# A change to a kernel

A Trainium2 kernel in raw Bass. Each change is traced through the code before it is run; then its result is given, and at the end why.

## The kernel

This version passes the check below. Parts that the changes do not touch are left out, as marked.

~~~python
from contextlib import ExitStack
import numpy as np
import concourse.bass as bass
from concourse import mybir
F32 = mybir.dt.float32
BF16 = mybir.dt.bfloat16
U16 = mybir.dt.uint16
I32 = mybir.dt.int32
U32 = mybir.dt.uint32
ALU = mybir.AluOpType
ACT = mybir.ActivationFunctionType
AX = mybir.AxisListType
# ... lines 13 to 20 left out
def _layout():
    at = 0
# ... lines 23 to 31 left out
    ]:
        COLS[name] = (at, n)
        at += n
    return at
# ... lines 36 to 40 left out
    def wait_ge(self, sem, value):
        if value > self.known.get(sem.name, 0):
            self.known[sem.name] = value
            self.eng.wait_ge(sem, value)
class Steps:
    def __init__(self, sem):
        self.sem, self.now = sem, 0
# ... lines 48 to 51 left out
def bc(ap, axis, shape):
    return ap.unsqueeze(axis).broadcast_to(shape)
def lanes(pieces, gap):
    order = {}
    for engine in ("PE", "DVE", "ACT", "POOL", "SP"):
        rows = [(at[engine] + gap * b, k, name, b) for k, (name, at) in enumerate(pieces) if engine in at for b in range(B)]
# ... lines 58 to 86 left out
    for engine, text in texts.items():
# ... lines 88 to 234 left out
UNITS = {"l0a_n": 1, "l0_q": 1, "l0_kv": 1, "l0_st": 1, "l0_sc0": 2, "l0_sc1": 2, "l0_o": 1, "l0_pj": 1,
         "g0_up": 2, "g3_up": 2, "m1_up": 2,
# ... lines 237 to 245 left out
FILL = (ORDER0["PE"] + ORDER1["PE"] + [("m1_up", e) for e in range(NEXP)]
        + ORDER2["PE"] + [("g3_up", s) for s in range(SLOTS[3])])
LN = ("l0a_n", "l0f_n", "l1a_n", "l1f_n", "l2a_n", "l2f_n", "l3a_n", "l3f_n")
XT_READ = {"l0a_n": ("l0_q", "l0_kv"), "l0f_n": ("l0t_r",), "l1a_n": ("l1_q", "l1_kv"), "l1f_n": ("l1t_r",), "l2a_n": ("l2_q", "l2_v"),
           "l2f_n": ("l2f_0", "l2f_1", "l2f_2"), "l3a_n": ("l3_q", "l3_lat"), "l3f_n": ("l3t_r",)}
LNSET = {"l0a_n": (0, 0), "l1a_n": (0, B), "l2a_n": (0, 2 * B), "l0f_n": (1, 0), "l1f_n": (1, B), "l2f_n": (1, 2 * B),
         "l3a_n": (2, 0), "l3f_n": (3, 0)}
TAIL0 = {"l0f_n": 0, "l1f_n": B, "l3f_n": 2 * B}
def ln_at(key):
    k, first = LNSET[key[0]]
    return k, first + key[1]
def tail_no(name, b):
    return TAIL0[name] + b
def count_units():
    out, at, uses = {}, {3: 0, 4: 0}, [0] * 4
    for name, b in FILL:
        ring = 4 if name[:2] == "l0" else 3
        for k in range(UNITS.get(name, 0)):
            u = at[ring] % ring
            out[name, b, k] = (u, uses[u])
            at[ring] += 1
            uses[u] += 1
    return out
UNIT = count_units()
SEMS = (["bar", "cst_in", "later_in", "zero0", "zero1", "zero3", "w1_in", "f2_in", "b2_in", "rows_in", "out_done",
         "pe_step", "dve_step", "act_step", "pool_step", "hb_clear",
         "bias_done", "stk0", "stk1", "max_row0", "max_row1",
         "pv0", "pv1", "og_out0", "og_out1",
         "logits_on", "hot", "tsub", "texp", "slots", "scatter0", "scatter1", "y0_in", "y1_in", "mixed",
         "tab", "pattern", "g_half", "gx0", "gx1", "gx2", "gx3", "gw0", "gw1", "gw2", "gw3", "turned", "gT", "g_act", "g_down", "g_y", "g_tok",
         "y_out0", "y_out1", "y_out2", "y_out3", "rope", "tanh", "padded", "q1_neg", "k1_neg", "q1_exp", "k1_exp", "q1_in", "q1_on", "k1_on",
         "mx0", "mx1", "m_tok", "y1_rows", "m_turn", "mT", "m_down", "m_out0", "m_out1", "m_y"]
        + [f"{n}{k}" for n in ("stats", "rstd", "xn_done") for k in range(4)]
        + [f"{n}{k}" for n in ("hi", "rest", "mid", "low", "max_hi", "max_mid", "max_low") for k in range(2)]
        + [f"x_in{b}" for b in range(8)] + [f"filled{u}" for u in range(4)] + [f"drained{u}" for u in range(4)])
def build(nc, inp, out):
    with ExitStack() as ctx:
        def sb(name, shape, dt=F32):
            return ctx.enter_context(nc.sbuf_tensor(name, shape, dt))
        PE, V, A, G, S = nc.tensor, nc.vector, nc.scalar, nc.gpsimd, nc.sync
        sem = {n: ctx.enter_context(nc.semaphore(n)) for n in SEMS}
# ... lines 287 to 296 left out
        XT = sb("XT", [128, 2, 576])
# ... lines 298 to 306 left out
        MW = sb("MW", [128, 8192])
# ... lines 308 to 317 left out
        tc4 = sb("tc4", [128, 4, D])
        oT4 = sb("oT4", [128, 4, D])
        hb2 = sb("hb2", [128, 3, T])
        mx = [sb(f"mx{i}", [128, 2, 8, 4]) for i in range(2)]
        rden = sb("rden", [128, 4 * H])
        cb = sb("cb", [128, 864], BF16)
        rt = sb("rt", [128, 1024])
        xr = [sb(f"xr{i}", [128, 4, 132]) for i in range(3)]
        hota = sb("hota", [128, NT, 8])
        gate = sb("gate", [128, NT])
        sidu = sb("sidu", [128, NT], U32)
        gidu = sb("gidu", [128, NT], U32)
        run = sb("run", [128, 8])
        tab = sb("tab", [128, 3, 23])
# ... lines 332 to 337 stand in the diff
        ps = ctx.enter_context(nc.psum_tensor("ps", [128, 8, 512], F32))
        def w(name):
            o, n = COLS[name]
            return W[:, o:o + n]
        ident = w("ident")
        identb = cb[:, 0:128]
        def dram(name, shape):
            return nc.dram_tensor(name, shape, F32, kind="Internal").ap()
        xs = {0: dram("xs0", (4 * 4096 + TS, 132)), 1: dram("xs1", (8192, 132)), 3: dram("xs3", (8 * 4096 + TS, 132))}
        ys = {0: dram("ys0", (4097 + 8 * 128, 128)), 1: dram("ys1", (4097 + 8 * 128, 128)), 3: out}
        IDC, NOBODY = 128, 65536.0
        zf = hb2[:, :, :].rearrange("p j t -> p (j t)")
        def zero_pieces():
            rows = []
# ... lines 352 to 360 left out
        def unit(key, k=0):
            u, n = UNIT[key[0], key[1], k]
            return u, n, ps[:, 2 * u:2 * u + 2, :].rearrange("p a n -> p (a n)")
        def after(key, k=0):
# ... lines 365 to 402 left out
        kvms = [rt[:, 144 * k:144 * k + 144] for k in range(4)]
        vflat = [Vp[k][:, :, :, :].rearrange("p c h e -> p (c h e)") for k in range(2)]
        q1 = [qf[k][:, :] for k in range(2)] + [vflat[k][:, 0:512] for k in range(2)]
        k1 = ktok + [vflat[k][:, 512:1024].rearrange("p (t d) -> p t d", t=4) for k in range(2)]
        l1v = [spl[i][:, :, :].rearrange("p k t -> p (k t)").bitcast(F32)[:, 0:516].rearrange("p (t n) -> p t n", t=4) for i in range(2)]
        l1v += [vflat[k][:, 1024:1540].rearrange("p (t n) -> p t n", t=4) for k in range(2)]
        yg1 = hb2[:, 0, :].rearrange("p (t d) -> p t d", t=4)
        rdens = [rden[:, 16 * k:16 * k + 16] for k in range(4)]
        mw1 = MW[:, 0:4096].rearrange("p (e f) -> p e f", e=8)
        mw2 = MW[:, 4096:8192].rearrange("p (c d) -> p c d", c=32)
        f2o = COLS["l0_kv"][0]
        f2 = W[:, f2o:f2o + 1152]
        b2v = XT[:, :, :].rearrange("p a t -> p (a t)")[:, 0:1024]
        hts1 = [vflat[k].rearrange("p (j t) -> p j t", j=4) for k in range(2)]
        room1 = tco[:, :, :, :].rearrange("p a t d -> p (a t d)")
        xst1 = [room1[:, 528 * k:528 * k + 528].rearrange("p (u d) -> p u d", u=4) for k in range(2)]
        tok1 = [gidu[:, 4 * x:4 * x + 4] for x in range(NEXP)]
        xsT1 = [tmpA[:, 1024 + 512 * k:1536 + 512 * k] for k in range(2)]
        ysb1 = [qf[k][:, :].rearrange("p (u d) -> p u d", u=4) for k in range(2)]
        P2 = [MW[:, 4096 + 2048 * k:6144 + 2048 * k] for k in range(2)]
        P3 = [MW[:, 2048 * k:2048 * k + 2048] for k in range(2)]
        opb = [[tmpA[:, 1024 * l + 512 * k:1024 * l + 512 * k + 512].rearrange("p (g q) -> p g q", g=4) for k in range(2)] for l in range(2)]
        tcs = [tco[:, 2 * l, :, :] for l in range(2)]
        ots = [tco[:, 2 * l + 1, :, :] for l in range(2)]
        eye64 = cb[:, 128:192]
        mM = cb[:, 192:480].rearrange("p (v k) -> p v k", v=3)
        mE = cb[:, 480:864].rearrange("p (v k) -> p v k", v=3)
        QORD, KORD = [0, 0, 0, 1, 1, 2], [0, 1, 2, 0, 1, 0]
        STACK = [224, 224]
        def col(h):
            return 1024 * (h // 8) + 512 * (h % 2), h % 8 // 2
        rope_t = rt[:, 0:512]
# ... lines 435 to 461 left out
        def pe_program(e):
            e = Seat(e)
            bars = 0
            def barrier():
                nonlocal bars
                bars += 1
                PE.drain().then_inc(sem["bar"], 1)
                e.wait_ge(sem["bar"], 5 * bars)
# ... lines 470 to 532 left out
            for name, b in ORDER0["PE"]:
# ... lines 534 to 561 left out
                elif name in ("l0_sc0", "l0_sc1"):
# ... lines 563 to 567 left out
                    for pp in range(2):
                        for c in range(2):
                            at = 128 * (2 * r + pp) + 64 * c
                            for g in range(4):
                                u, n, p = unit((name, b), g // 2)
                                o = 512 * (g % 2) + 256 * pp
                                m = PE.matmul(p[64 * c:64 * c + 64, o:o + 256], l0_kt[i][32 * g:32 * g + 32, at:at + 64],
                                              l0_qm[i][32 * g:32 * g + 32, :, at:at + 64], start=True, stop=True,
# ... lines 576 to 612 left out
            def g0_turn(s):
                e.wait_ge(gx[s % 4], 16 * (s // 4 + 1))
                e.wait_ge(sem["gT"], s)
                for v in range(2):
                    m = PE.transpose(ps[:, 6, 128 * v:128 * v + 128], xst0[s % 4][:, v, 0:128], ident)
# ... lines 618 to 631 left out
            def g0_down(s):
# ... lines 633 to 636 left out
                for v in range(2):
                    for j in range(4):
                        at = 256 * v + 128 * (j // 2)
                        m = PE.matmul(ps[:, 7, at:at + 128], h[:, j, 128 * v:128 * v + 128], wt_[:, 1024 + 128 * j:1152 + 128 * j],
# ... lines 641 to 691 left out
                        m = PE.matmul(p[:, 128 * t:128 * t + 128], oT4[:, t, :], w("l1_proj"), start=True, stop=True)
                    m.then_inc(filled[u], 1)
                elif name == "l1t_r":
                    route(1, b)
                elif name == "l1t_c":
                    count(1, b)
            barrier()
            def m_turn(x):
                e.wait_ge(mxs[x % 2], 16 * (x // 2 + 1))
                e.wait_ge(sem["mT"], x)
                for v in range(4):
                    m = PE.transpose(ps[:, 6, 128 * v:128 * v + 128], xst1[x % 2][:, v, 0:128], ident)
                m.then_inc(sem["m_turn"], 1)
# ... lines 705 to 716 stand in the diff
                    m_turn(x + 1)
                e.wait_ge(sem["mT"], x + 1)
                for k in range(2):
                    u, n, p = unit(("m1_up", x), k)
                    e.wait_ge(drained[u], n)
                    for jj in range(2):
                        j = 2 * k + jj
                        m = PE.matmul(p[:, 512 * jj:512 * jj + 512], mw1[:, x, 128 * j:128 * j + 128], xsT1[x % 2], start=True, stop=True)
                    m.then_inc(filled[u], 1)
                if x > 0:
                    m_down(x - 1)
            m_down(NEXP - 1)
            barrier()
            for name, b in ORDER2["PE"]:
# ... lines 731 to 748 left out
                elif name[:4] == "l2_m":
                    t = int(name[4])
                    for half in range(2):
                        u, n, p = unit((name, b), half)
                        e.wait_ge(drained[u], n)
                        for r in range(4):
                            v = 0 if t == 0 and r == 0 else (2 if t == 3 and r == 3 else 1)
                            for k in range(2):
                                PE.matmul(p[32 * r:32 * r + 32, 512 * k:512 * k + 384], eye64[64 * k:64 * k + 64, 0:32],
                                          bc(mM[64 * k:64 * k + 64, v, :], 1, [64, 4, 96]), start=True, stop=False,
                                          tile_position=(64 * k, 32 * r), skip_group_check=True)
                        e.wait_ge(stk[0], STACK[0] * (b + 1))
                        for s in range(4):
                            for r in range(4):
                                at = 128 * t + 32 * r
                                for k in range(2):
                                    m = PE.matmul(p[32 * r:32 * r + 32, 512 * k + 96 * s:512 * k + 96 * s + 96],
                                                  Q2[64 * k:64 * k + 64, 4 * half + s, at:at + 32], K2[64 * k:64 * k + 64, 4 * half + s, at:at + 96],
# ... lines 767 to 770 left out
                elif name[:4] == "l2_e":
                    t = int(name[4])
                    for half in range(2):
                        u, n, p = unit((name, b), half)
                        e.wait_ge(drained[u], n)
                        for c in range(2):
                            v = 0 if 2 * t + c == 0 else (2 if 2 * t + c == 7 else 1)
                            for k in range(2):
                                PE.matmul(p[:, 512 * k + 256 * c:512 * k + 256 * c + 256], mE[64 * k:64 * k + 64, v, :],
                                          bc(eye64[64 * k:64 * k + 64, :], 1, [64, 4, 64]), start=(c == 0), stop=False,
                                          tile_position=(64 * k, 0), skip_group_check=True)
                        e.wait_ge(max_row[0], 96 * (b + 1))
                        for c in range(2):
                            at = 128 * t + 64 * c
                            for s in range(4):
                                for k in range(2):
                                    o = 512 * k + 256 * c + 64 * s
                                    m = PE.matmul(p[:, o:o + 64], K2[64 * k:64 * k + 64, 4 * half + s, at:at + 128], Q2[64 * k:64 * k + 64, 4 * half + s, at:at + 64],
                                                  start=False, stop=True, tile_position=(64 * k, 0), skip_group_check=True)
                        m.then_inc(filled[u], 1)
                elif name[:4] == "l2_o":
# ... lines 792 to 797 left out
                    for c in range(2):
                        for h in range(H):
                            g, j = h // 4, h % 4
                            at = 128 * g + 64 * c
                            o = col(h)[0] + 256 * c + 64 * col(h)[1]
                            m = PE.matmul(ps[32 * j:32 * j + 16, 6, at:at + 64], Vp[0][:, 2 * t + c, h, :], P2[t % 2][:, o:o + 64],
# ... lines 804 to 871 left out
                elif name[:4] == "l3_b":
# ... lines 873 to 880 left out
                    for h in range(H):
                        g, j = h // 4, h % 4
                        m = PE.matmul(ps[32 * j:32 * j + 16, 7, 128 * g:128 * g + 128], Vp[1][:, 4 * i + kt, h, :],
# ... lines 884 to 891 left out
            def grouped3():
                wts, hts, xst, xsT, ysb = gviews(3)
                NS, s0 = SLOTS[3], SLOT0[3]
                def turn_x(s):
                    e.wait_ge(gx[s % 4], 16 * (RING0[3][s % 4] + s // 4 + 1))
                    e.wait_ge(sem["gT"], s0 + s)
                    for v in range(2):
                        m = PE.transpose(ps[:, 6, 128 * v:128 * v + 128], xst[s % 4][:, v, 0:128], ident)
                    m.then_inc(sem["turned"], 1)
                def down(s):
# ... lines 902 to 905 left out
                    for v in range(2):
                        for j in range(4):
                            m = PE.matmul(ps[:, 7, 256 * v:256 * v + 128], h[:, j, 128 * v:128 * v + 128], wt_[:, 512 + 128 * j:640 + 128 * j],
# ... lines 909 to 928 left out
        def dve_program(e):
# ... lines 930 to 932 left out
            def barrier():
                nonlocal bars
                bars += 1
                V.drain().then_inc(sem["bar"], 1)
                e.wait_ge(sem["bar"], 5 * bars)
# ... lines 938 to 982 left out
            def best(L, b):
# ... lines 984 to 993 left out
                own.end(V.tensor_tensor(out=t0, in0=src, in1=bc(top, 2, [128, 4, E]), op=ALU.is_equal))
                settled()
                own.end(V.tensor_tensor(out=t0, in0=t0, in1=bc(w("first")[:, 0:E], 1, [128, 4, E]), op=ALU.mult))
# ... lines 997 to 999 left out
                V.tensor_tensor(out=hot, in0=t0, in1=bc(r2, 2, [128, 4, E]), op=ALU.is_equal).then_inc(sem["hot"], 1)
            def weights(L, b):
# ... lines 1002 to 1009 left out
                if L == 0:
# ... lines 1011 to 1024 left out
                    own.end(V.tensor_tensor(out=d, in0=d, in1=bc(rs[:, 2, :], 2, [128, 4, 4]), op=ALU.mult))
# ... lines 1026 to 1032 left out
                else:
                    V.tensor_tensor(out=rb[:, 1, :, :], in0=lg[:, :, 0:8], in1=bc(rs[:, 0, :], 2, [128, 4, 8]),
# ... lines 1035 to 1065 left out
            def index(L, b):
# ... lines 1067 to 1074 left out
                if L == 1:
                    kp = rb[:, 6, :, :]
                    own.end(V.tensor_tensor(out=kp, in0=v, in1=bc(w("lim"), 1, [128, 4, 8]), op=ALU.is_lt))
# ... lines 1078 to 1118 left out
            def tables0():
                NS, NB = SLOTS[0], 4 * B
# ... lines 1121 to 1126 left out
                own.end(V.tensor_tensor(out=four(cnt), in0=runs0, in1=bc(w("run0"), 1, [128, B, 4]), op=ALU.subtract))
# ... lines 1128 to 1130 left out
                own.end(V.tensor_tensor(out=cmp, in0=bc(cnt, 2, [128, NB, 16]), in1=bc(w("kk"), 1, [128, NB, 16]), op=ALU.is_gt))
# ... lines 1132 to 1142 left out
                own.end(V.tensor_tensor(out=big, in0=bc(sl, 2, [128, NS, NB]), in1=bc(end, 1, [128, NS, NB]), op=ALU.is_ge))
# ... lines 1144 to 1146 left out
                own.end(V.scalar_tensor_tensor(out=four(val), in0=bc(w("eid")[:, 0:4], 1, [128, B, 4]), scalar=4096.0, in1=four(val),
# ... lines 1148 to 1151 left out
                own.end(V.tensor_tensor(out=big, in0=big, in1=bc(step, 1, [128, NS, NB]), op=ALU.mult))
                settled()
                at, es = tab[:, 0, 0:NS], tab[:, 1, 0:NS]
                own.end(V.tensor_reduce(out=at, in_=big, axis=AX.X, op=ALU.add))
                settled()
                own.end(V.scalar_tensor_tensor(out=at, in0=sl, scalar=float(TS), in1=at, op0=ALU.mult, op1=ALU.add))
                settled()
                own.end(V.tensor_scalar(out=at, in0=at, scalar1=val[:, 0:1], scalar2=4.0 * 4096, op0=ALU.add, op1=ALU.min))
                settled()
                own.end(V.tensor_copy(row_at[:, 0, 0:NS], at))
                own.end(V.tensor_scalar(out=at, in0=at, scalar1=1.0 / 4096, scalar2=None, op0=ALU.mult))
                settled()
                three = flat[:, 0:3 * NS].rearrange("p (s n) -> p s n", s=NS)
                own.end(V.tensor_tensor(out=three, in0=bc(at, 2, [128, NS, 3]), in1=bc(w("eid")[:, 1:4], 1, [128, NS, 3]), op=ALU.is_ge))
# ... lines 1166 to 1169 left out
            def tables3():
                E, NS = 8, 23
# ... lines 1172 to 1181 left out
                own.end(V.tensor_tensor(out=cmp, in0=bc(cnt, 2, [128, E, 16]), in1=bc(w("kk"), 1, [128, E, 16]), op=ALU.is_gt))
# ... lines 1183 to 1191 left out
                own.end(V.tensor_tensor(out=big, in0=bc(sl, 2, [128, NS, E]), in1=bc(end, 1, [128, NS, E]), op=ALU.is_ge))
# ... lines 1193 to 1197 left out
                own.end(V.tensor_tensor(out=big, in0=bc(es, 2, [128, NS, E]), in1=bc(w("eid")[:, 0:E], 1, [128, NS, E]), op=ALU.is_equal))
                settled()
                b2 = f(512, NS * E).rearrange("p (s e) -> p s e", s=NS)
                own.end(V.tensor_tensor(out=b2, in0=big, in1=bc(sta, 1, [128, NS, E]), op=ALU.mult))
# ... lines 1202 to 1212 left out
            own.end(V.memset(npow[:, :], -0.5))
            own.end(V.memset(XT[:, :, :], 0.0))
            settled()
            own.end(V.memset(ps[:, :, :], 0.0))
# ... lines 1217 to 1220 left out
            for name, b in ORDER0["DVE"]:
# ... lines 1222 to 1227 left out
                elif name == "l0_kv":
# ... lines 1229 to 1233 left out
                    V.tensor_tensor(out=ktok[i], in0=pv[:, :, 0:128], in1=bc(w("l0_bkv")[:, 0:128], 1, [128, 4, 128]), op=ALU.add)
                    for j in range(4):
                        m = V.tensor_tensor(out=vpad[i][:, :, :, j, 8 * j:8 * j + 8],
                                            in0=pv[:, :, 128:256].rearrange("p t (g j e) -> p t g j e", g=4, j=4)[:, :, :, j, :],
                                            in1=bc(w("l0_bkv")[:, 128:256].rearrange("p (g j e) -> p g j e", g=4, j=4)[:, :, j, :], 1, [128, 4, 4, 8]),
                                            op=ALU.add)
                    m.then_inc(drained[u], 1)
                elif name in ("l0_sc0", "l0_sc1"):
# ... lines 1242 to 1244 left out
                    for half in range(2):
                        u, n, p = unit((name, b), half)
                        e.wait_ge(filled[u], n + 1)
                        V.tensor_tensor(out=l0_P(i, r, half).rearrange("p (h q) -> p h q", h=16), in0=p.rearrange("p (h q) -> p h q", h=16),
                                        in1=bc(w("causal64"), 1, [128, 16, 64]), op=ALU.mult).then_inc(drained[u], 1)
# ... lines 1250 to 1271 left out
            def g0_down(s):
                y, x_ = ysb0[s % 4], xst0[s % 4]
                e.wait_ge(sem["g_half"], s + 1)
                for v in range(2):
                    m = V.scalar_tensor_tensor(out=y[:, v, :], in0=ps[:, 7, 256 * v + 128:256 * v + 256], scalar=x_[:, v, 130:131],
# ... lines 1277 to 1283 left out
            for name, b in ORDER1["DVE"]:
# ... lines 1285 to 1308 left out
                elif name == "l1_kv":
# ... lines 1310 to 1315 left out
                    V.tensor_tensor(out=k1[i], in0=pv[:, :, 0:128], in1=bc(w("l1_bkv")[:, 0:128], 1, [128, 4, 128]), op=ALU.add)
                    V.tensor_tensor(out=l1v[i][:, :, 0:128], in0=pv[:, :, 128:256], in1=bc(w("l1_bkv")[:, 128:256], 1, [128, 4, 128]),
# ... lines 1318 to 1321 left out
                elif name == "l1_st":
# ... lines 1323 to 1326 left out
                    V.tensor_tensor(out=kvms[i][:, 0:128].rearrange("p (h e) -> p h e", h=H), in0=p[:, 0:128].rearrange("p (h e) -> p h e", h=H),
                                    in1=bc(w("hmask_nat"), 2, [128, H, 8]), op=ALU.mult)
                    V.tensor_scalar(out=kvms[i][:, 128:144], in0=w("hmask_nat"), scalar1=p[:, 128:129], scalar2=None,
                                    op0=ALU.mult).then_inc(drained[u], 1)
                elif name == "l1_o":
# ... lines 1332 to 1341 left out
                    V.tensor_tensor(out=tc4[:, :, :].rearrange("p t (h e) -> p t h e", h=H), in0=pv[:, :, 0:128].rearrange("p t (h e) -> p t h e", h=H),
                                    in1=bc(rd, 3, [128, 4, H, 8]), op=ALU.mult).then_inc(drained[u], 1)
                elif name == "l1_pj":
                    x_at[b] = (sem["bias_done"], B + b + 1)
                    add_x4((name, b), b)
                elif name[:2] == "l1":
                    tail(1, name, b)
            barrier()
            def m_turn(x):
                if x > 1:
                    for k in range(2):
                        e.wait_ge(filled_of(("m1_up", x - 2), k), after(("m1_up", x - 2), k))
                e.wait_ge(sem["m_turn"], x + 1)
                V.tensor_copy(xsT1[x % 2], ps[:, 6, :]).then_inc(sem["mT"], 1)
                e.wait_ge(mxs[x % 2], 16 * (x // 2 + 1))
                V.tensor_tensor(out=tok1[x], in0=xst1[x % 2][:, :, IDC], in1=w("trow")[:, 4 * (x % 2):4 * (x % 2) + 4],
                                op=ALU.min).then_inc(sem["m_tok"], 1)
# ... lines 1359 to 1367 stand in the diff
                    m_turn(x + 1)
                if x > 0:
                    m_down(x - 1)
            m_down(NEXP - 1)
            barrier()
            for i in range(2):
                V.memset(XT[:, i, 0:32], 0.0).then_inc(sem["padded"], 1)
                V.memset(XT[:, i, 544:576], 0.0).then_inc(sem["padded"], 1)
                V.memset(Vp[i][:, :, :, 8:9], 1.0).then_inc(sem["padded"], 1)
            start_run("run3", 8)
            def rope(key, dst, scale):
                u, n, p = unit(key)
                no = 2 * key[1] + (1 if key[0] == "l3_k" else 0)
                e.wait_ge(low[1], 2 * key[1])
# ... lines 1382 to 1386 left out
            def out_t(key, l, t):
# ... lines 1388 to 1396 left out
                V.tensor_tensor(out=tcs[l][:, t, :].rearrange("p (h e) -> p h e", h=H), in0=pv[:, :, 0:8], in1=bc(rdens[k], 2, [128, H, 8]),
# ... lines 1398 to 1456 left out
            def grouped3():
                wts, hts, xst, xsT, ysb = gviews(3)
                NS, s0 = SLOTS[3], SLOT0[3]
                def turn_x(s):
# ... lines 1461 to 1464 left out
                    V.tensor_copy(xsT[s % 2], ps[:, 6, 0:256]).then_inc(sem["gT"], 1)
                def down(s):
# ... lines 1467 to 1472 left out
                    for v in range(2):
                        own.end(V.tensor_tensor(out=y[:, v, :], in0=ps[:, 7, 256 * v:256 * v + 128], in1=wt_[:, 1028:1156], op=ALU.add))
# ... lines 1475 to 1488 left out
        def act_program(e):
            e = Seat(e)
            bars = 0
            def barrier():
                nonlocal bars
                bars += 1
                A.drain().then_inc(sem["bar"], 1)
                e.wait_ge(sem["bar"], 5 * bars)
            def xt_copy(key):
# ... lines 1498 to 1504 left out
                A.copy(xt_cols(key), p[:, 0:512]).then_inc(drained[u], 1)
            def ln_norm(key):
# ... lines 1507 to 1511 left out
                for t in range(4):
                    m = A.activation(dst[:, t, 0:128], X[:, 4 * b + t, :], ACT.Identity, bias=rst[:, k, 2, t:t + 1], scale=rst[:, k, 1, t:t + 1])
                m.then_inc(xn_done[k], 1)
            def split1(key, l, ready, value):
# ... lines 1516 to 1520 left out
                for j in range(2):
                    A.copy(spls[l][j][:, 0, :], qks[l][j]).then_inc(hi[l], 1)
            def split2(key, l):
                b = key[1]
                for j in range(2):
                    e.wait_ge(rest[l], 2 * b + j + 1)
                    A.copy(spls[l][j][:, 1, :], qks[l][j]).then_inc(mid[l], 1)
            barrier()
            for name, b in ORDER0["ACT"]:
# ... lines 1530 to 1532 left out
                elif name == "l0_q":
# ... lines 1534 to 1537 left out
                    for j in range(4):
                        A.activation(l0_qm[i][:, j, :], p[:, 0:512], ACT.Identity, bias=w("l0_bqj")[:, j:j + 1], scale=w("jmask")[:, j:j + 1])
                    A.activation(qf[i][:, :], p[:, 0:512], ACT.Identity, bias=w("l0_bq"))
                    A.activation(l0_kt[i], p[:, 512:1024], ACT.Identity, bias=w("l0_bk")).then_inc(drained[u], 1)
                elif name == "l0_o":
# ... lines 1543 to 1546 left out
                    A.copy(l0_oT[i].rearrange("p (t c q) -> p c t q", t=4, c=2),
                           p.rearrange("p (c n) -> p c n", c=2)[:, :, 0:256].rearrange("p c (t q) -> p c t q", t=4)).then_inc(drained[u], 1)
                elif name == "l0t_r":
                    u, n, p = unit((name, b))
                    e.wait_ge(drained[u], n + 1)
                    A.activation(lgs[b % 2][:, :, :], lgs[b % 2][:, :, :], ACT.Sigmoid).then_inc(sem["logits_on"], 1)
            barrier()
            def g0_turn(s):
# ... lines 1555 to 1558 left out
                A.copy(xsT0[s % 2], ps[:, 6, 0:256]).then_inc(sem["gT"], 1)
            def g0_up(s):
                if s > 1:
                    e.wait_ge(sem["g_down"], s - 1)
                for k in range(2):
                    u, n, p = unit(("g0_up", s), k)
                    e.wait_ge(filled[u], n + 1)
                    A.activation(hts0[s % 2][:, 2 * k:2 * k + 2, :].rearrange("p j t -> p (j t)"), p[:, 0:512], ACT.Tanh,
                                 scale=0.5).then_inc(sem["g_act"], 1)
            def g0_down(s):
# ... lines 1569 to 1572 left out
                for v in range(2):
                    m = A.activation(y[:, v, :], ps[:, 7, 256 * v:256 * v + 128], ACT.Identity, scale=x_[:, v, 129:130])
                m.then_inc(sem["g_half"], 1)
            for name, b in ORDER1["ACT"]:
# ... lines 1577 to 1587 left out
                elif name == "l1_q":
# ... lines 1589 to 1592 left out
                    A.activation(q1[i], p[:, 0:512], ACT.Identity, bias=w("l1_bq")).then_inc(drained[u], 1)
                elif name in ("l1_qe", "l1_ke"):
# ... lines 1595 to 1598 left out
                    e.wait_ge(sem["q1_on" if j == 0 else "k1_on"], b)
                    A.activation(rr[j][:, :], src, ACT.Relu, scale=-1.0).then_inc(sem["q1_neg" if j == 0 else "k1_neg"], 1)
                    e.wait_ge(sem["q1_neg" if j == 0 else "k1_neg"], b + 1)
                    A.activation(rr[j][:, :], rr[j][:, :], ACT.Exp, scale=-1.0).then_inc(sem["q1_exp" if j == 0 else "k1_exp"], 1)
                elif name == "l1_tr":
                    u, n, p = unit((name, b))
                    if b > 0:
                        e.wait_ge(filled_of(("l1_pj", b - 1)), after(("l1_pj", b - 1)))
                    e.wait_ge(filled[u], n + 1)
                    A.copy(oT4[:, :, :].rearrange("p t d -> p (t d)"), p[:, 0:512]).then_inc(drained[u], 1)
                elif name == "l1t_w":
                    d = rbs[b % 2][:, 1, :, :]
                    e.wait_ge(sem["tsub"], b + 1)
                    A.activation(d, d, ACT.Exp).then_inc(sem["texp"], 1)
# ... lines 1613 to 1619 stand in the diff
                    for jj in range(2):
                        j = 2 * k + jj
                        m = A.activation(hts1[x % 2][:, j, :], p[:, 512 * jj:512 * jj + 512], ACT.Relu, bias=w("l1_b1")[:, 4 * x + j:4 * x + j + 1])
                    m.then_inc(drained[u], 1)
            barrier()
            for name, b in ORDER2["ACT"]:
                i = b % 2
                if name in LN:
                    xt_copy((name, b))
                elif name == "l2_q":
                    u, n, p = unit((name, b))
                    e.wait_ge(low[0], 2 * b)
                    e.wait_ge(filled[u], n + 1)
                    A.activation(qf[0][:, :], p[:, 0:512], ACT.Identity, scale=ATT_SCALE)
                    A.copy(kf[:, :], p[:, 512:1024]).then_inc(drained[u], 1)
# ... lines 1635 to 1640 left out
                elif name == "l2_v":
# ... lines 1642 to 1645 left out
                    for c in range(8):
                        m = A.copy(Vp[0][:, c, :, 0:8], p[:, 128 * c:128 * c + 128].rearrange("p (h e) -> p h e", h=H))
                    m.then_inc(drained[u], 1)
                elif name == "l3_v":
# ... lines 1650 to 1653 left out
                    for t in range(4):
                        m = A.copy(Vp[1][:, 4 * i + t, :, 0:8], p[:, 128 * t:128 * t + 128].rearrange("p (h e) -> p h e", h=H))
                    m.then_inc(drained[u], 1)
                elif name[:4] == "l2_e":
# ... lines 1658 to 1660 left out
                    for half in range(2):
                        u, n, p = unit((name, b), half)
                        e.wait_ge(filled[u], n + 1)
                        A.activation(P2[t % 2][:, 1024 * half:1024 * half + 1024], p, ACT.Exp).then_inc(drained[u], 1)
                elif name[:4] == "l3_e":
# ... lines 1666 to 1668 left out
                    for half in range(2):
                        u, n, p = unit((name, b), half)
                        e.wait_ge(filled[u], n + 1)
                        A.activation(P3[k % 2][:, 1024 * half:1024 * half + 1024], p, ACT.Exp).then_inc(drained[u], 1)
                elif name[:4] == "l2_o":
# ... lines 1674 to 1678 left out
                    A.copy(opb[0][t % 2].rearrange("p g q -> p (g q)"), ps[:, 6, :]).then_inc(og_out[0], 1)
                elif name[:4] == "l3_b" and BLK3[int(name[4])][0] == BLK3[int(name[4])][1]:
# ... lines 1681 to 1685 left out
                    A.copy(opb[1][t % 2].rearrange("p g q -> p (g q)"), ps[:, 7, :]).then_inc(og_out[1], 1)
                elif name in ("l2_u", "l3_u"):
# ... lines 1688 to 1693 left out
                    A.copy(ots[l][:, :, :].rearrange("p t d -> p (t d)"), p[:, 0:512]).then_inc(drained[u], 1)
                elif name in ("l2f_0", "l2f_1", "l2f_2"):
# ... lines 1696 to 1699 left out
                    if b:
                        e.wait_ge(filled_of(("l2f_o", b - 1)), after(("l2f_o", b - 1)))
                    e.wait_ge(filled[u], n + 1)
                    A.activation(hb2[:, j, :], p[:, 0:512], ACT.Tanh, scale=0.5).then_inc(sem["tanh"], 1)
                elif name == "l3_lat":
                    u, n, p = unit((name, b))
                    if b:
                        for reader in ("l3_k", "l3_v"):
                            e.wait_ge(filled_of((reader, b - 1)), after((reader, b - 1)))
                    e.wait_ge(filled[u], n + 1)
                    A.copy(lat, p[0:64, 0:512]).then_inc(drained[u], 1)
                elif name == "l3t_w":
                    d = rbs[0][:, 1, :, :]
# ... lines 1713 to 1718 stand in the diff
                NS, s0 = SLOTS[3], SLOT0[3]
                for s in range(NS):
                    if s > 1:
                        e.wait_ge(sem["g_down"], s0 + s - 1)
                    h, wt_ = hts[s % 2], wts[s % 4]
                    e.wait_ge(gw[s % 4], 16 * (RING0[3][s % 4] + s // 4 + 1))
                    for k in range(2):
                        u, n, p = unit(("g3_up", s), k)
                        e.wait_ge(filled[u], n + 1)
                        for jj in range(2):
                            j = 2 * k + jj
                            m = A.activation(h[:, j, :], p[:, 256 * jj:256 * jj + 256], ACT.Gelu, bias=wt_[:, 1024 + j:1025 + j])
                        m.then_inc(drained[u], 1)
            grouped3()
        def pool_program(e):
            e = Seat(e)
            own = Steps(sem["pool_step"])
            bars = 0
# ... lines 1737 to 1743 stand in the diff
                e.wait_ge(stats[k], no + 1)
                e.wait_ge(xn_done[k], no)
                own.end(G.tensor_scalar(out=rst[:, k, 0, :], in0=bmv[:, k, :, 1], scalar1=1e-5, scalar2=None, op0=ALU.add))
                e.wait_ge(own.sem, own.now)
                if key[0][:2] != "l1":
                    G.tensor_tensor(out=rst[:, k, 1, :], in0=rst[:, k, 0, :], in1=npow[:, :], op=ALU.pow).then_inc(rstd_on[k], 1)
                    return
                own.end(G.tensor_tensor(out=rst[:, k, 1, :], in0=rst[:, k, 0, :], in1=npow[:, :], op=ALU.pow))
                own.end(G.tensor_scalar(out=rst[:, k, 2, :], in0=bmv[:, k, :, 0], scalar1=-1.0, scalar2=None, op0=ALU.mult))
                e.wait_ge(own.sem, own.now)
                G.tensor_tensor(out=rst[:, k, 2, :], in0=rst[:, k, 2, :], in1=rst[:, k, 1, :], op=ALU.mult).then_inc(rstd_on[k], 1)
            def add_bias(key, name):
                b = key[1]
                k, no = ln_at(key)
                e.wait_ge(xn_done[k], no + 1)
                G.tensor_tensor(out=X[:, 4 * b:4 * b + 4, :], in0=X[:, 4 * b:4 * b + 4, :], in1=bc(w(name), 1, [128, 4, 128]),
                                op=ALU.add).then_inc(sem["bias_done"], 1)
            def split1(key, l, ready, value):
                b = key[1]
                e.wait_ge(ready, value)
                for j in range(2):
                    e.wait_ge(hi[l], 2 * b + j + 1)
                    G.tensor_tensor(out=qks[l][j], in0=qks[l][j], in1=spls[l][j][:, 0, :], op=ALU.subtract).then_inc(rest[l], 1)
            def split2(key, l):
                b = key[1]
                for j in range(2):
                    e.wait_ge(rest[l], 2 * b + j + 1)
                    e.wait_ge(mid[l], 2 * b + j + 1)
                    G.tensor_tensor(out=spls[l][j][:, 2, :], in0=qks[l][j], in1=spls[l][j][:, 1, :], op=ALU.subtract).then_inc(low[l], 1)
            def split_max(key, l):
# ... lines 1774 to 1782 left out
                G.tensor_copy(msp[l][:, 0, :], mv).then_inc(max_hi[l], 1)
                e.wait_ge(max_hi[l], 2 * no + 1)
                G.tensor_tensor(out=mv, in0=mv, in1=msp[l][:, 0, :], op=ALU.subtract).then_inc(max_hi[l], 1)
                e.wait_ge(max_hi[l], 2 * no + 2)
                G.tensor_copy(msp[l][:, 1, :], mv).then_inc(max_mid[l], 1)
                e.wait_ge(max_mid[l], no + 1)
                G.tensor_tensor(out=msp[l][:, 2, :], in0=mv, in1=msp[l][:, 1, :], op=ALU.subtract).then_inc(max_low[l], 1)
            def scatter(L, b):
# ... lines 1791 to 1795 left out
                for t in range(4):
                    G.indirect_dma_start(out=xs[L], out_offset=bass.IndirectOffsetOnAxis(ap=sidu[:, 4 * b + t:4 * b + t + 1], axis=0),
                                         in_=src[:, t, :], in_offset=None).then_inc(scat[n % 2], 16)
            own.end(G.memset(zf, 0.0))
            for i in range(2):
                G.memset(Vp[i][:, :, :, :], 0.0)
            e.wait_ge(own.sem, own.now)
            G.memset(zf[:, 0:1056].rearrange("p (r d) -> p r d", r=8)[:, :, IDC:IDC + 1], NOBODY).then_inc(sem["pattern"], 1)
# ... lines 1804 to 1814 left out
            def put(s, k, dst, y, how):
                e.wait_ge(sem["g_tok"], s + 1)
                for v in range(2):
                    at = bass.IndirectOffsetOnAxis(ap=toku[:, k, v:v + 1], axis=0)
                    G.indirect_dma_start(out=dst, out_offset=at, in_=y[:, v, :], in_offset=None, compute_op=how).then_inc(y_out[k], 16)
            for name, b in ORDER1["POOL"]:
                if name in ("l1a_s", "l1f_s"):
                    rstd((name, b))
                elif name == "g0_p":
                    put(b, b % 4, ys[0], ysb0[b % 4], ALU.bypass)
                elif name == "l1a_y":
                    add_bias(("l1a_n", b), "l1_bproj")
                elif name == "l1t_x":
                    scatter(1, b)
            for k in range(2):
                e.wait_ge(scat[k], 64 * B)
# ... lines 1831 to 1838 stand in the diff
                e.wait_ge(m_out[k], 64 * (NEXP // 2))
            barrier()
            for name, b in ORDER2["POOL"]:
                if name in ("l2a_s", "l2f_s", "l3a_s", "l3f_s"):
                    rstd((name, b))
                elif name in ("l2_n1", "l3_n1"):
                    split_max((name, b), int(name[1]) - 2)
                elif name == "l2_p1":
                    split1((name, b), 0, drained_of(("l2_q", b)), after(("l2_q", b)))
                elif name == "l3_p1":
                    split1((name, b), 1, sem["rope"], 2 * b + 2)
                elif name in ("l2_p2", "l3_p2"):
                    split2((name, b), int(name[1]) - 2)
                elif name in ("l3_q", "l3_k"):
                    dst = qks[1][0 if name == "l3_q" else 1]
                    e.wait_ge(drained_of((name, b)), after((name, b)))
                    G.tensor_tensor(out=dst, in0=dst, in1=rope_t, op=ALU.add).then_inc(sem["rope"], 1)
# ... lines 1856 to 1866 left out
        def sp_program(e):
            e = Seat(e)
            bars = 0
            def barrier():
                nonlocal bars
                bars += 1
                S.drain().then_inc(sem["bar"], 1)
                e.wait_ge(sem["bar"], 5 * bars)
            def stack(key, l):
# ... lines 1876 to 1878 left out
                for k in range(2):
                    S.dma_start(dst[0][64 * k + 6:64 * k + 23:8, :, :].rearrange("p s t -> p (s t)").bitcast(U16), inp["zeros"]).then_inc(stk[l], 16)
                for o in range(3):
                    for j in range(2):
                        at = 32 if l == 0 and j == 1 else 0
                        e.wait_ge(part[o], 2 * b + j + 1)
                        for blk in range(6):
                            if order[j][blk] == o:
                                S.dma_start(dst[j][blk:128:8, :, at:at + T], spls[l][j][:, o, :]).then_inc(stk[l], 16)
            def slot_row(i, s, top):
                return nc.values_load(row_at[0:1, i, s:s + 1], engines=[mybir.EngineType.SP], min_val=0, max_val=top,
                                      skip_runtime_bounds_check_because="made from counts of tokens: not negative, and held below the tables' ends")
            def fetch_w(L, s):
                k, E = s % 4, 4 if L == 0 else 8
                src = inp["l0_moe"] if L == 0 else inp["l3_moe"]
                S.dma_start(gviews(L)[0][k], src[bass.ds(slot_row(1, s, 128 * E - 128), 128), :]).then_inc(gw[k], 16)
            def fetch_x(L, s):
                k, E = s % 4, 4 if L == 0 else 8
                rows = xs[L][bass.ds(slot_row(0, s, E * 4096), TS), :].rearrange("(p u) d -> p u d", u=2)
                S.dma_start(gviews(L)[2][k], rows).then_inc(gx[k], 16)
            def grouped_ahead(L):
                if L == 0:
                    for b in (B - 2, B - 1):
                        e.wait_ge(filled_of(("l0_o", b)), after(("l0_o", b)))
                else:
# ... lines 1904 to 1916 stand in the diff
            for b in range(1, B):
                S.dma_start(X[:, 4 * b:4 * b + 4, :], inp["x"][:, 4 * b:4 * b + 4, :]).then_inc(sem[f"x_in{b}"], 16)
            S.dma_start(W[:, NW0:NW], inp["pack"][:, NW0:NW]).then_inc(sem["later_in"], 16)
            S.dma_start(cb[:, :].bitcast(U16), inp["cbf"]).then_inc(sem["later_in"], 16)
            e.wait_ge(sem["cst_in"], 16)
            barrier()
            e.wait_ge(sem["pattern"], 1)
            for name, b in ORDER0["SP"]:
                if name == "zero":
                    k, dst, src = zeros[b]
                    S.dma_start(dst, src).then_inc(zero_sem[k], 16)
            for first, n in ((0, 1), (4097, 512), (4609, 512)):
                S.dma_start(out[first:first + n, :].rearrange("(p r) d -> p (r d)", p=min(n, 128)), zf[0:min(n, 128), 0:128 * n // min(n, 128)]).then_inc(sem["out_done"], 16)
# ... lines 1930 to 1932 left out
            for r, n in ((0, 1536), (1536, 1536), (3072, 1024)):
                S.dma_start(ys[1][1 + r:1 + r + n, :].rearrange("(p r) d -> p (r d)", p=128), zf[:, 0:n]).then_inc(sem["y1_rows"], 16)
# ... lines 1935 to 1937 left out
            for name, b in ORDER1["SP"]:
                if name == "g0_f":
                    fetch(0, b)
                elif name == "f2":
                    S.dma_start(f2.bitcast(I32), inp["l2_ffn"]).then_inc(sem["f2_in"], 16)
                elif name == "l1_get":
                    due = min(2 * (b + 1) + 3, SLOTS[0])
                    for k in range(4):
                        e.wait_ge(y_out[k], 32 * len(range(k, due, 4)))
                    e.wait_ge(sem["mixed"], b)
                    S.dma_start(yg1, ys[0][1 + T * b:1 + T * b + T, :].rearrange("(t p) d -> p t d", p=128)).then_inc(sem["y0_in"], 16)
                elif name == "w1":
                    e.wait_ge(sem["g_down"], SLOTS[0])
                    S.dma_start(MW[:, 512 * b:512 * b + 512], inp["l1_moe"][:, 512 * b:512 * b + 512]).then_inc(sem["w1_in"], 16)
            e.wait_ge(sem["w1_in"], 256)
            barrier()
            def m_fetch(x):
                if x > 1:
# ... lines 1956 to 1964 stand in the diff
            for x in range(2, NEXP):
                m_fetch(x)
            e.wait_ge(sem["rows_in"], 192)
            barrier()
            for name, b in ORDER2["SP"]:
                if name == "l2_get":
                    e.wait_ge(sem["mixed"], B + b)
                    S.dma_start(xr[0][:, :, 0:128], ys[1][1 + T * b:1 + T * b + T, :].rearrange("(t p) d -> p t d", p=128)).then_inc(sem["y1_in"], 16)
                elif name == "l2_p2":
                    if b:
                        e.wait_ge(filled_of(("l2_e3", b - 1), 1), after(("l2_e3", b - 1), 1))
                    stack(("l2_p1", b), 0)
                elif name == "l3_p2":
# ... lines 1978 to 1981 left out
                elif name in ("l2_n2", "l3_n2"):
# ... lines 1983 to 1990 left out
                    for o in range(3):
                        for k in range(2):
                            S.dma_start(dst[64 * k + 8 * o + 6:64 * k + 8 * o + 7, :, :], mT[l][32 * k:32 * k + 32, o, :]).then_inc(max_row[l], 16)
# ... lines 1994 to 2052 left out
    both = lambda a, times: bits(np.tile(a.reshape(2, 1, 8, -1), (1, 2, 1, times)).reshape(2, 16, -1))
# ... lines 2054 to 2063 left out
def kernel(**inputs):
# ... lines 2065 to 2106 left out
    arrays["l1_b2"] = _spread(z["L1_ffn_b2"].reshape(1024))
# ... lines 2108 to 2121 left out
~~~

## The check

Each version is built for the chip and then run in the instruction-level simulator with its race detector on. The run must end, and the outputs must be finite and agree with the reference within bounds. A version can fail by a data race, a semaphore race, a deadlock, NaN or inf, wrong values, a read of memory that it has not written, or a refusal by the build. The simulator fills memory that was never written with NaN and refuses most reads of bytes that still belong to an earlier tile.

## Change 1, to the kernel above

~~~diff
--- before.py
+++ after.py
@@ -332,6 +332,7 @@
         toku = sb("toku", [128, 4, 2], U32)
         row_at = sb("row_at", [128, 2, 23], I32)
         npow = sb("npow", [128, 4])
+        mark = sb("mark", [128, 2])
         xp = [sb(f"xp{i}", [128, 4, 128]) for i in range(2)]
         spm = [sb(f"spm{i}", [128, 3, T], BF16) for i in range(2)]
         tl0 = sb("tl0", [128, 296])
@@ -705,12 +706,12 @@
             def m_down(x):
                 for k in range(2):
                     e.wait_ge(drained_of(("m1_up", x), k), after(("m1_up", x), k))
-                e.wait_ge(sem["m_y"], x)
+                e.wait_ge(sem["m_y"], 4 * x)
                 for v in range(4):
                     for j in range(4):
                         m = PE.matmul(ps[:, 7, 128 * v:128 * v + 128], hts1[x % 2][:, j, 128 * v:128 * v + 128], mw2[:, 4 * x + j, :],
                                       start=(j == 0), stop=(j == 3), skip_group_check=True)
-                m.then_inc(sem["m_down"], 1)
+                    m.then_inc(sem["m_down"], 1)
             m_turn(0)
             for x in range(NEXP):
                 if x < NEXP - 1:
@@ -1359,9 +1360,10 @@
             def m_down(x):
                 e.wait_ge(sem["b2_in"], 16)
                 e.wait_ge(m_out[x % 2], 64 * (x // 2))
-                e.wait_ge(sem["m_down"], x + 1)
-                V.tensor_tensor(out=ysb1[x % 2], in0=ps[:, 7, :].rearrange("p (u d) -> p u d", u=4),
-                                in1=bc(b2v[:, 128 * x:128 * x + 128], 1, [128, 4, 128]), op=ALU.add).then_inc(sem["m_y"], 1)
+                for v in range(4):
+                    e.wait_ge(sem["m_down"], 4 * x + v + 1)
+                    V.tensor_tensor(out=ysb1[x % 2][:, v, :], in0=ps[:, 7, 128 * v:128 * v + 128], in1=b2v[:, 128 * x:128 * x + 128],
+                                    op=ALU.add).then_inc(sem["m_y"], 1)
             m_turn(0)
             for x in range(NEXP):
                 if x < NEXP - 1:
@@ -1613,7 +1615,7 @@
             barrier()
             for x in range(NEXP):
                 if x > 1:
-                    e.wait_ge(sem["m_down"], x - 1)
+                    e.wait_ge(sem["m_down"], 4 * (x - 1))
                 for k in range(2):
                     u, n, p = unit(("m1_up", x), k)
                     e.wait_ge(filled[u], n + 1)
@@ -1713,6 +1715,7 @@
                     e.wait_ge(sem["tsub"], B + b + 1)
                     A.activation(d, d, ACT.Exp).then_inc(sem["texp"], 1)
                     A.dma_start(out[1 + T * b:1 + T * b + T, :].rearrange("(t p) d -> p t d", p=128), X[:, 4 * b:4 * b + 4, :]).then_inc(sem["out_done"], 16)
+            A.activation(mark[:, 1:2], npow[:, 0:1], ACT.Gelu)
             barrier()
             def grouped3():
                 wts, hts, xst, xsT, ysb = gviews(3)
@@ -1737,7 +1740,7 @@
             def barrier():
                 nonlocal bars
                 bars += 1
-                G.drain().then_inc(sem["bar"], 1)
+                G.memset(mark[:, 0:1], 0.0).then_inc(sem["bar"], 1)
                 e.wait_ge(sem["bar"], 5 * bars)
             def rstd(key):
                 k, no = ln_at((key[0][:-1] + "n", key[1]))
@@ -1831,8 +1834,8 @@
             barrier()
             for x in range(NEXP):
                 e.wait_ge(sem["m_tok"], x + 1)
-                e.wait_ge(sem["m_y"], x + 1)
                 for v in range(4):
+                    e.wait_ge(sem["m_y"], 4 * x + v + 1)
                     G.indirect_dma_start(out=ys[1], out_offset=bass.IndirectOffsetOnAxis(ap=tok1[x][:, v:v + 1], axis=0),
                                          in_=ysb1[x % 2][:, v, :], in_offset=None).then_inc(m_out[x % 2], 16)
             for k in range(2):
@@ -1904,13 +1907,13 @@
                     e.wait_ge(pvd[0], 4 * B)
                     e.wait_ge(pvd[1], len(BLK3) * B)
                 e.wait_ge(sem["tab"], 1 if L == 0 else 2)
-                for s in range(4):
+                for s in range(2):
                     fetch_w(L, s)
             def fetch(L, s):
                 if s > 3:
                     e.wait_ge(sem["g_tok"], SLOT0[L] + s - 3)
                 fetch_x(L, s)
-                if s > 3:
+                if s > 1:
                     fetch_w(L, s)
             S.dma_start(X[:, 0:4, :], inp["x"][:, 0:4, :]).then_inc(sem["x_in0"], 16)
             S.dma_start(W[:, 0:NW0], inp["pack"][:, 0:NW0]).then_inc(sem["cst_in"], 16)
@@ -1956,9 +1959,9 @@
                     e.wait_ge(sem["m_turn"], x - 1)
                     e.wait_ge(sem["m_tok"], x - 1)
                 S.dma_start(xst1[x % 2], xs[1][512 * x:512 * x + 512, :].rearrange("(u p) d -> p u d", p=128)).then_inc(mxs[x % 2], 16)
-            S.dma_start(b2v, inp["l1_b2"]).then_inc(sem["b2_in"], 16)
             m_fetch(0)
             m_fetch(1)
+            S.dma_start(b2v, inp["l1_b2"]).then_inc(sem["b2_in"], 16)
             for n in range(2):
                 for tile, name in [(K2, "l2_krows"), (Q2, "l2_qrows")] + [(K3[i], "l3_krows") for i in range(2)] + [(Q3[i], "l3_qrows") for i in range(2)]:
                     S.dma_start(tile[6 + n:128:8, :, :].rearrange("p s t -> p (s t)").bitcast(U16), inp[name][n, :, :]).then_inc(sem["rows_in"], 16)
~~~

### Trace

1. The hunks, in the diff's order.
- a. New SBUF tensor `mark`, [128, 2] fp32.
- b. PE `m_down`: the `m_y` wait becomes `4 * x`; `m_down` is incremented once per `v`. PSUM bank 7.
- c. DVE `m_down`: one add over bank 7 becomes four adds of 128 columns, each behind `m_down >= 4 * x + v + 1`, each incrementing `m_y`. Touches `ysb1`, `b2v`.
- d. ACT wait `m_down >= 4 * (x - 1)` before it writes `hts1[x % 2]`.
- e. New ACT Gelu from `npow[:, 0:1]` into `mark[:, 1:2]`, before a barrier.
- f. POOL barrier: `G.drain()` becomes `G.memset(mark[:, 0:1], 0.0)`, carrying the `bar` increment.
- g. POOL scatter waits `m_y >= 4 * x + v + 1` per `v`.
- h. SP: `grouped_ahead` fetches 2 weight slots instead of 4; `fetch` calls `fetch_w` for `s > 1`. Semaphores `gw`, `g_tok`.
- i. The `b2v` load moves behind `m_fetch(0)` and `m_fetch(1)`.

2. Space and legality. `mark` adds 8 bytes per partition; the other tensors' shapes are left out, so no total can be formed. The new DVE add has one PSUM input, `ps[:, 7, 128 * v:128 * v + 128]`, one SBUF input and an SBUF output, all [128, 128] fp32. The Gelu and the memset touch SBUF only. These operands are legal.

3. Counts of `m_down` and `m_y`. `mw1` is viewed with `e=8` and `mw2` has 32 chunks indexed `4 * x + j`, so x runs 0 to 7. PE and DVE each increment four times per expert, 32 in all.
- PE wait: x=0 needs `m_y >= 0`; x=1 needs 4; x=4 needs 16; x=7 needs 28. Each equals all four adds of expert x-1, so PE overwrites bank 7 only after DVE has finished the previous expert.
- DVE wait: x=0 needs 1, 2, 3, 4; x=4 needs 17 to 20; x=7 needs 29 to 32.
- ACT wait: x=2 needs 4, all of `m_down(0)`, which read `hts1[0]`; x=7 needs 24, all of `m_down(5)`, which read `hts1[1]`. The reuse of `hts1` is covered.
- POOL wait: x=0, v=0 needs 1; x=7, v=3 needs 32. The add that raises `m_y` to that value is the writer of `ysb1[x % 2][:, v, :]`.
Each semaphore has one incrementing engine. The Trainium skill, "TensorE: Matmul & The Clock Gate", states that matmuls start and end in program order, so each `m_down` value names one finished group. Every wait is reachable; no cycle arises among these four.

4. Does the finer handoff let PE and DVE meet in bank 7? All four groups write one bank: `ps` is [128, 8, 512] fp32, so `ps[:, 7, :]` is 2048 bytes per partition, and `v` selects bytes 0-511, 512-1023, 1024-1535, 1536-2047, on all 128 partitions.
Trip x=0:
- PE passes the `drained` waits and `m_y >= 0`. These are the only waits, and they stand above `for v in range(4)`.
- PE runs v=0, j=0..3 into columns 0:128; the j=3 matmul raises `m_down` to 1.
- DVE passes `m_down >= 1` and reads `ps[:, 7, 0:128]`.
- PE continues with v=1, j=0..3 into `ps[:, 7, 128:256]`, then v=2 and v=3. No wait on `m_y` lies between these groups.
DVE's read of v=0 and PE's writes of v=1, 2, 3 therefore have no order in either direction. The same holds for DVE's v=1 read against PE's v=2 and v=3, and v=2 against v=3. Only the v=3 read (`m_down >= 4`) follows all PE writes. At x=4 the read at count 17 is unordered with the groups that give 18, 19, 20; at x=7 the read at 29 with those that give 30 to 32.

5. Do disjoint columns excuse it? The Trainium skill, "PSUM — Partial Sum Buffer", states that two engines on one bank and quadrant collide even at different addresses, and that PSUM is guarded by bank and quadrant, not by address. Both parties cover all four quadrants of bank 7. The removed line `e.wait_ge(sem["m_down"], x + 1)`, with one increment after all 16 matmuls, was the guard. This is raw Bass, with orders written by hand, and nothing printed replaces it. The read and the writes form an unordered PSUM bank conflict.

6. Accumulation in bank 7. The matmuls and their `start=(j == 0)` flags are unchanged. Each group closes at j=3 before the next `start` clears the bank's written-bits, and clearing bits leaves data in place. The sums of earlier columns stay readable.

7. Reuse of `ysb1`. DVE still waits `m_out[x % 2] >= 64 * (x // 2)`: x=2 needs 64, the four scatters of expert 0 at 16 each; x=7 needs 192. Further increments on that semaphore come only after this expert's adds, so the count is unambiguous.

8. The POOL barrier. The memset writes `mark[:, 0:1]`; ACT writes `mark[:, 1:2]`, other bytes, and nothing reads `mark`. Successive memsets of column 0 are separated by POOL's own `e.wait_ge(sem["bar"], 5 * bars)`, which includes the previous memset's increment. The drain that is lost covered earlier POOL instructions. Before the printed barriers POOL waits on `scat[k] >= 64 * B` and `m_out[k] >= 64 * (NEXP // 2)`, which close the DMAs on those semaphores; the `put` DMAs on `y_out` are waited for by SP in `l1_get`, before SP's own barrier. The printed compute instructions carry their own increments, except `G.memset(Vp[i][:, :, :, :], 0.0)`; the barrier's memset is a later POOL compute instruction, so its `bar` increment covers that one too. `bar` still receives five increments per barrier.

9. The Gelu. `npow` is written by `V.memset(npow[:, :], -0.5)` at the start of the DVE program, several barriers earlier, with `V.drain()` in each. The result Gelu(-0.5) is finite, and the following `A.drain()` completes it.

10. Weight fetches. Slots 0 and 1 load in `grouped_ahead`; slots 2 and 3 load in `fetch(L, 2)` and `fetch(L, 3)`, where the `s > 3` wait does not apply. Each s is still fetched once into `s % 4`, so `gw` counts match `16 * (RING0[3][s % 4] + s // 4 + 1)`. The loads come later in SP's program, behind the same `tab` wait, and from s=4 the `g_tok` wait is unchanged. No guard is lost.

11. The `b2v` load stays between the same two barriers; `m_fetch(0)` and `m_fetch(1)` skip the `x > 1` waits, so SP reaches it at once. DVE's `e.wait_ge(sem["b2_in"], 16)` precedes the first read.

12. Weighing. Counts, operands and fetch changes close. The POOL barrier closes too: its memset's increment covers the earlier POOL compute. The fault shown by printed lines is in steps 4 and 5: in layer 1's `m_down(0)`, DVE reads bank 7 after the first group while PE's next three groups write the same bank with no ordering wait, a gap present on every schedule and for every expert. The forecast is a data race, as a PSUM bank conflict on bank 7.

Verdict before the run: it fails with a data race (chance of passing: 14 in 100).

### Result

The version failed with a data race.

~~~text
PsumBankConflict: PSUM bank conflict (core 0): DVE READ(ps) and the earlier PE WRITE(ps) both use PSUM bank 7, partitions 0-31, and nothing orders them: the earlier instruction is PE instruction #2312 and engine DVE is only synchronized with PE instructions through #2302.
Prior Instruction I-2736 :  PE Matmult out=[dt.float32@ps_set+3968:[[4096, 128], [1, 128]]] in=[dt.float32@MW_set+4224:[[8192, 128], [1, 128]], dt.float32@Vp0_set+896:[[2048, 128], [1, 128]]] start_tensor_calc=False stop_tensor_calc=False tile_size=(128, 128) tile_position=(0, 0) 
Current Instruction I-14928 : DVE TensorTensor wait:S[m_down]>=1 out=[dt.float32@qf0_set:[[512, 128], [1, 128]]] in=[dt.float32@ps_set+3584:[[4096, 128], [1, 128]], dt.float32@XT_set:[[1152, 128], [1, 128]]] op=AluOpType.add  update:S[m_y]++1
~~~

## Trying a fix

Steps 4 and 5 found it: the DVE read at `ps_set+3584` (v=0, `m_down` >= 1) is unordered with PE's write at `ps_set+3968` (v=3), #2312 against synchronization through #2302. In this fix every expert's first read follows all four groups; a DVE wait supplies that while `m_y` stays per quarter.

~~~diff
--- before.py
+++ after.py
@@ -1362,5 +1362,5 @@
                 e.wait_ge(m_out[x % 2], 64 * (x // 2))
                 for v in range(4):
-                    e.wait_ge(sem["m_down"], 4 * x + v + 1)
+                    e.wait_ge(sem["m_down"], 4 * x + 4)
                     V.tensor_tensor(out=ysb1[x % 2][:, v, :], in0=ps[:, 7, 128 * v:128 * v + 128], in1=b2v[:, 128 * x:128 * x + 128],
                                     op=ALU.add).then_inc(sem["m_y"], 1)
~~~

DVE now enters bank 7 only at `m_down` 4, 8, up to 32, after PE's last group of that expert; PE's `m_y >= 4 * x` still guards the next overwrite. All these counts are reachable, and no space is added. The four adds still release POOL's scatters one by one. The main risk is a second fault hidden by this one, chiefly at the POOL barrier without its drain; its memset follows the earlier POOL work in queue order, so a pass is likely. Chance of passing: 86 in 100.

The patched version passed the check.

The pass confirms that waiting for all four groups removes the conflict; the patched version was not run on a chip. The patch cures the fault and keeps four adds and POOL's release per quarter. It gives up the overlap of DVE's adds with PE's later groups of the same expert, so PE's three earlier increments per expert release nobody on their own. The POOL memset, the Gelu and the moved loads passed together with it, and no run tested them alone.

## Why change 1 failed

The rule comes from the Trainium skill, "PSUM — Partial Sum Buffer": two engines must not use one bank and quadrant at once, even at disjoint columns. Before the change, one increment after all 16 matmuls and the wait `m_down >= x + 1` covered the whole bank.

On a chip the run would go wrong where the accesses overlap in time: that page reports a collision error and wrong reads (not run).

The trace in hindsight. Steps 4 and 5 decided it, and both hold. Step 3 took eight experts from the `e=8` view, since `NEXP` is left out. Step 8 took the POOL barrier's memset to cover the earlier POOL compute; the patched version keeps that memset and passes, so the simulator accepts it, which settles nothing about the chip. Step 10 rested on the unprinted `RING0` and on callers of `fetch` of which only `fetch(0, b)` is printed; step 9 rested on an unprinted barrier count. Step 7 is wrong that further increments of `m_out` come only after this expert's adds: POOL's first scatter waits only for the add of v=0, so it can raise `m_out` before the other three adds. This does no harm, since DVE's wait stands above all four adds and those increments are ordered after it. Step 2 says that the other tensors' shapes are left out; only some are, which is still enough to prevent a total.

To carry over. When a PE-to-DVE handoff is split into finer semaphore steps, map each piece to its PSUM bank and quadrants, and check that every matmul that writes the bank and quadrants of a read is ordered before or after that read. Disjoint columns are not enough: the pieces must lie in different banks or different quadrants, or the accesses must be ordered.
